# A change to a kernel

A Trainium2 kernel in Tile. Each change is traced through the code before it is run; then its result is given, and at the end why.

## The inputs

From the reference program:

~~~python
kernel_name = 'mk_perceiver_d1_seqx_r2_4c6a2c'
~~~

The reference program's inputs, by name, type and shape:

~~~text
x: float32 [2, 512, 512]
ctx_768: float32 [2, 8192, 384]
mask_BxS2_bf1: bool [2, 8192]
L0_xattn_Wq: float32 [512, 512]
L0_xattn_Wk: float32 [384, 512]
L0_xattn_Wv: float32 [384, 512]
L0_xattn_Wo: float32 [512, 512]
L0_attn_Wq_amp: float32 [512, 512]
L0_attn_Wk_amp: float32 [512, 512]
L0_attn_Wq_phi: float32 [512, 512]
L0_attn_Wk_phi: float32 [512, 512]
L0_attn_Wv: float32 [512, 512]
L0_attn_Wo: float32 [512, 512]
L0_attn_score_log_scale: float32 [16]
L0_ffn_w_router: float32 [512, 16]
L0_ffn_w_fc: float32 [16, 512, 256]
L0_ffn_w_gate: float32 [16, 512, 256]
L0_ffn_w_proj: float32 [16, 256, 512]
~~~

## The kernel

This version passes the check below. Parts that the changes do not touch are left out, as marked.

~~~python
import math
from contextlib import ExitStack
import numpy as np
import concourse.bass as bass
import concourse.tile as tile
from concourse import mybir
from concourse.masks import make_identity
from concourse._compat import with_exitstack
F32 = mybir.dt.float32
I32 = mybir.dt.int32
U8 = mybir.dt.uint8
BF16 = mybir.dt.bfloat16
AF = mybir.ActivationFunctionType
ALU = mybir.AluOpType
AX = mybir.AxisListType
PSUM = bass.MemoryType.PSUM
P = 128
B, S, D = 2, 512, 512
H, HD = 16, 32
NT = B * S // P
TB = S // P
ND = D // P
M, CD = 8192, 384
NC = CD // P
CH = 1024
NCH = M // CH
NKT = CH // P
NPAIR = H // 2
NG = H // 4
E, CAP, FF = 16, 64, 256
NF = FF // P
BIG = 2.0**100
LN_EPS = 1e-5
PI_LO = 3.1415925
@with_exitstack
def perceiver_kernel(ctx: ExitStack, tc: tile.TileContext, a, out: bass.AP):
    nc = tc.nc
    const = ctx.enter_context(tc.tile_pool(name="const", bufs=1))
    ident = const.tile([P, P], F32, name="ident")
    make_identity(nc, ident)
    identb = const.tile([P, P], BF16, name="identb")
    nc.vector.tensor_copy(identb, ident)
    ones = const.tile([P, P], F32, name="ones")
    nc.gpsimd.memset(ones, 1.0)
    iota_p_i = const.tile([P, 1], I32, name="iota_p_i")
    nc.gpsimd.iota(iota_p_i, pattern=[[0, 1]], base=0, channel_multiplier=1)
    iota_p = const.tile([P, 1], F32, name="iota_p")
    nc.vector.tensor_copy(iota_p, iota_p_i)
    dram = ctx.enter_context(tc.tile_pool(name="dram", bufs=1, space=bass.MemoryType.DRAM))
    normed = dram.tile([B * S, D], F32, name="normed")
    results = [dram.tile([E * CAP, D], F32, name=f"results_{b}") for b in range(B)]
    max_parts = [const.tile([P, TB, 4, HD], BF16, name=f"parts_{i}") for i in range(2)]
    big = ctx.enter_context(tc.tile_pool(name="big", bufs=10))
    mid = ctx.enter_context(tc.tile_pool(name="mid", bufs=22))
    def b8(name, shape=(P, ND, S)):
        return big.tile(list(shape), F32, tag="b8", name=name)
    def m4(name, shape=(P, 2, S)):
        return mid.tile(list(shape), F32, tag="m4", name=name)
    xs = const.tile([P, NT, D], F32, name="xs")
    x_in = a["x"].rearrange("b (t p) d -> p (b t) d", p=P)
    def inv_sqrt(pool, y, v, tag):
        shape = list(v.shape)
        t = pool.tile(shape, F32, tag=f"{tag}_t", name=f"{tag}_t")
        nc.scalar.activation(t, v, AF.Sqrt)
        nc.vector.reciprocal(y, t)
        nc.vector.tensor_tensor(t, y, y, ALU.mult)
        nc.vector.tensor_tensor(t, t, v, ALU.mult)
        nc.vector.tensor_scalar(t, t, -0.5, 1.5, ALU.mult, ALU.add)
        nc.vector.tensor_tensor(y, y, t, ALU.mult)
    lnp = ctx.enter_context(tc.tile_pool(name="ln", bufs=2))
    eps = const.tile([P, 1], F32, name="eps")
    nc.gpsimd.memset(eps, LN_EPS)
    def norm_pieces(b, keep=None, aside=False):
        pool = lnp
# ... lines 75 to 77 left out
        def stats(i):
            st = pool.tile([P, 6], F32, tag="ln_st", name="ln_st")
            nc.vector.bn_stats(st, xs[:, b * TB + i, :])
# ... lines 81 to 84 left out
        def normed(i):
            if keep is not None:
                xn = keep[:, i, :]
            elif i % 2 == 0:
                tiles.pair = m4("ln_xn", (P, 2, D))
                xn = tiles.pair[:, 0, :]
            else:
                xn = tiles.pair[:, 1, :]
            nc.vector.tensor_scalar(
                xn, xs[:, b * TB + i, :], mv[:, i, 0:1], rstd[:, i : i + 1], ALU.subtract, ALU.mult
            )
            tiles.append(xn)
        less = pool.tile([P, TB], F32, tag="ln_less", name="ln_less")
        t = pool.tile([P, TB], F32, tag="ln_t2", name="ln_t2")
        def newton():
# ... lines 100 to 102 left out
            nc.gpsimd.tensor_scalar(t, t, -0.5, 1.5, ALU.mult, ALU.add)
# ... lines 104 to 106 left out
        def normed_aside(i):
            if keep is not None:
                tiles.append(keep[:, i, :])
            else:
                if i % 2 == 0:
                    tiles.pair = m4("ln_xn", (P, 2, D))
                tiles.append(tiles.pair[:, i % 2, :])
            nc.scalar.activation(
                tiles[-1], xs[:, b * TB + i, :], AF.Identity, bias=less[:, i : i + 1], scale=rstd[:, i : i + 1]
# ... lines 116 to 119 left out
        def scale_of(lo, hi):
            some = slice(lo, hi)
# ... lines 122 to 126 left out
            nc.vector.tensor_scalar(t[:, some], t[:, some], -0.5, 1.5, ALU.mult, ALU.add)
            nc.vector.tensor_tensor(rstd[:, some], rstd[:, some], t[:, some], ALU.mult)
        def scaled(i):
# ... lines 130 to 133 left out
            tiles.append(keep[:, i, :])
            nc.scalar.activation(
                tiles[-1], xs[:, b * TB + i, :], AF.Identity, bias=less[:, i : i + 1], scale=rstd[:, i : i + 1]
# ... lines 137 to 139 left out
        if aside:
            pieces += [
                lambda: nc.gpsimd.tensor_scalar(v, mv[:, :, 1], LN_EPS, None, ALU.add),
# ... lines 143 to 154 left out
    def turn(ps, pstag, src, dst, copy):
        pt = ps.tile([P, 4, P], F32, tag=pstag, name="pt")
        for c in range(4):
            nc.tensor.transpose(pt[:, c, :], src[:, c * P : (c + 1) * P], ident)
        copy(dst, pt)
    def by_chunk(t):
        return [t[:, c, :] for c in range(ND)]
    class Ring:
        def __init__(self, pool):
            self.pool, self.n = pool, 0
        def __call__(self, at=None):
            if at is None:
                at, self.n = self.n, self.n + 1
            return self.pool.tile([P, S], F32, tag=f"s{at % 8}", name="s")
        def tile(self, shape, *_, **__):
            t = self()
            return t if len(shape) == 2 else t.rearrange("p (a b) -> p a b", a=shape[1])
    def columns(out, lhsT, rhs, start, stop):
        for j in range(4):
            q = slice(j * HD, (j + 1) * HD)
            nc.tensor.matmul(out[q], lhsT[:, q], rhs, start=start, stop=stop)
    def cross_attention(tail):
        with ExitStack() as st:
            wp = st.enter_context(tc.tile_pool(name="xa_w", bufs=1))
            sm = st.enter_context(tc.tile_pool(name="xa_sm", bufs=2))
            bank = Ring(st.enter_context(tc.tile_pool(name="xa_ps", bufs=1, space=PSUM)))
            class Bank:
                def __init__(self, bank):
                    self.bank = bank
                def tile(self, shape, *_, **__):
                    return self.bank if len(shape) == 2 else self.bank.rearrange("p (a b) -> p a b", a=shape[1])
            chunks = [(b, c) for b in range(B) for c in range(NCH)]
            steps = [(i, g) for i in range(len(chunks)) for g in range(NG)]
            ctx_tiles, mask_tiles, bias_tiles, v_tiles, k_tiles = {}, {}, {}, {}, {}
            def load_chunk(i, pieces=1):
                b, c = chunks[i]
                t = [m4("ctx", (P, CH)) for j in range(NC)]
# ... lines 192 to 194 left out
                nc.sync.dma_start(m8, row.to_broadcast([P, CH]))
                for hf in range(pieces):
                    at = slice(hf * CH // pieces, (hf + 1) * CH // pieces)
# ... lines 198 to 200 left out
            wkv = [m4("wkv", (P, 2, D)) for _ in range(NC)]
            wk, wv = ([wkv[j // 2][:, j % 2, :] for j in range(n, n + NC)] for n in (0, NC))
            wo = b8("wo")
            q_tiles = {(b, u): m4("qT") for b in range(B) for u in range(2)}
            acc = [m4("acc") for g in range(NG)]
# ... lines 206 to 211 left out
            cms = [[wp.tile([P, TB, 4, 3], F32, name=f"cm_{g}_{i}") for i in range(2)] for g in range(NG)]
            plus = wp.tile([P, P], BF16, name="plus")
            minus = wp.tile([P, P], BF16, name="minus")
# ... lines 215 to 218 left out
            kmul = wp.tile([P, B], F32, name="kmul")
            kadd = wp.tile([P, B], F32, name="kadd")
            kf = wp.tile([P, NG, B], F32, name="kf")
            def prepare(qp):
                for i in range(TB):
                    nc.sync.dma_start(xs[:, i, :], x_in[:, i, :])
                mc8 = qp.tile([P, B, M // P], U8, name="mc8")
                nc.scalar.dma_start(mc8, a["mask_BxS2_bf1"].rearrange("b (p n) -> p b n", p=P))
                wq = b8("wq")
# ... lines 228 to 233 left out
                nc.sync.dma_start(xs[:, TB:, :], x_in[:, TB:, :])
# ... lines 235 to 238 left out
                left = qp.tile([P, M // P], F32, name="left")
                nc.vector.tensor_copy(left, left_i)
                is_bias = qp.tile([P, 1], F32, name="is_bias")
                eq = qp.tile([P, 1], F32, name="is_row")
                for j in range(4):
                    nc.vector.tensor_scalar(eq if j else is_bias, iota_p, 32.0 * j + 3.0, None, ALU.is_equal)
                    if j:
                        nc.vector.tensor_tensor(is_bias, is_bias, eq, ALU.add)
                nc.vector.tensor_scalar(eq, is_bias, -1.0, None, ALU.add)
# ... lines 248 to 250 left out
                val = qp.tile([P, B, M // P], F32, name="val")
                vm = qp.tile([P, B], F32, name="vm")
                pieces[0]()
                nc.vector.tensor_tensor(val, left.unsqueeze(1).to_broadcast([P, B, M // P]), mc8, ALU.mult)
                nc.vector.tensor_reduce(vm, val, AX.X, ALU.max)
                pm = bank()
                nc.tensor.transpose(pm[:B, :P], vm, ident)
                pieces[1]()
                vb = qp.tile([B, 1], F32, name="vb")
                nc.vector.tensor_reduce(vb, pm[:B, :P], AX.X, ALU.max)
                dg = qp.tile([B, B], F32, name="dg")
                nc.vector.tensor_scalar(dg, ident[:B, :B], vb, None, ALU.mult)
                pf = bank()
                nc.tensor.matmul(pf[:, :B], ones[:B, :], dg, start=True, stop=True)
                pieces[2]()
                first = qp.tile([P, B], F32, name="first")
                nc.vector.tensor_scalar(first, pf[:, :B], -1.0, float(M), ALU.mult, ALU.add)
                nc.vector.tensor_scalar_min(first, first, M - 1.0)
                at = qp.tile([P, B], F32, name="at")
                nc.vector.tensor_scalar(at, first, rows, None, ALU.add)
                at_i = [qp.tile([P, 1], I32, name=f"at_{i}") for i in range(NC * B)]
                cf1 = [qp.tile([P, 1], F32, name=f"cf_{i}") for i in range(NC * B)]
                cf = qp.tile([P, NC, B], F32, name="cf")
                table = a["ctxT"].rearrange("b c (k o) -> (b c k) o", o=1)
                for b in range(B):
                    for c in range(NC):
                        i = c * B + b
                        nc.vector.tensor_scalar(at_i[i], at[:, b : b + 1], float((b * CD + c * P) * M), None, ALU.add)
                        nc.gpsimd.indirect_dma_start(
                            out=cf1[i],
                            out_offset=None,
                            in_=table,
                            in_offset=bass.IndirectOffsetOnAxis(ap=at_i[i], axis=0),
                        )
                anyb = qp.tile([P, B], F32, name="anyb")
                nc.vector.tensor_scalar_min(anyb, pf[:, :B], 1.0)
                nc.vector.tensor_scalar(kmul, anyb, is_bias, BIG, ALU.mult, ALU.mult)
                nc.vector.tensor_scalar(kadd, kmul, -1.0, eq, ALU.mult, ALU.add)
                xnT = [b8("xnT") for _ in range(B)]
                def turned(b, tiles, i):
                    turn(Bank(bank()), "j", tiles[i], xnT[b][:, :, i * P : (i + 1) * P], nc.scalar.copy)
                def query(b, g):
# ... lines 293 to 295 left out
                    nc.scalar.mul(qT(b, g, slice(0, P), slice(0, S)), pq, HD**-0.5)
                def first_keys(b):
                    for c in range(NC):
                        nc.vector.tensor_copy(cf[:, c, b : b + 1], cf1[c * B + b])
                    pk = bank()
                    for g in range(NG):
                        for c in range(NC):
                            columns(
                                pk[:, g : g + 1],
# ... lines 305 to 309 left out
                    nc.vector.tensor_copy(kf[:, :, b], pk[:, :NG])
# ... lines 311 to 318 left out
                more = {("q", b, g): lambda b=b, g=g: query(b, g) for b in range(B) for g in range(NG)}
# ... lines 320 to 322 left out
            def make_bias(i):
                t = sm.tile([P, CH], BF16, tag="mb", name="mb")
                b = chunks[i][0]
                nc.gpsimd.tensor_scalar(
                    t, mask_tiles[i], kmul[:, b : b + 1], kadd[:, b : b + 1], ALU.mult, ALU.add
                )
                bias_tiles[i] = t
            def k_half(n, hf, bank):
                i, g = steps[n]
                b, t = chunks[i][0], ctx_tiles[i]
                if hf == 0:
                    k_tiles[n] = m4("k", (P, CH))
                k = k_tiles[n]
                keys = slice(hf * S, (hf + 1) * S)
                def part(j):
                    columns(bank, wk[j][:, g * P : (g + 1) * P], t[j][:, keys], j == 0, j == NC - 1)
                    if j == NC - 1:
                        nc.vector.scalar_tensor_tensor(
                            k[:, keys], bank, kf[:, g, b : b + 1], mask_tiles[i][:, keys], ALU.subtract, ALU.mult
                        )
                return part
            def v_tile(i, kt, bank):
                if kt == 0:
                    v_tiles[i] = [b8("v", (P, NKT // 2, D)) for _ in range(2)]
                v, t = v_tiles[i][kt // (NKT // 2)], ctx_tiles[i]
                def part(j):
                    columns(bank, t[j][:, kt * P : (kt + 1) * P], wv[j], j == 0, j == NC - 1)
                    if j == NC - 1:
                        nc.scalar.copy(v[:, kt % (NKT // 2), :], bank)
                return part
            def score_max(s, n, idx, j):
                i, g = steps[n]
                qt, hf = idx // 2, idx % 2
                r = slice(j * HD, (j + 1) * HD)
                nc.tensor.matmul(
                    s,
                    qT(chunks[i][0], g, r, slice(qt * P, (qt + 1) * P)),
                    k_tiles[n][r, hf * S : (hf + 1) * S],
# ... lines 361 to 363 left out
            def score_exp(s, n, kt, j):
                i, g = steps[n]
                keys = slice(kt * P, (kt + 1) * P)
                r = slice(j * HD, (j + 1) * HD)
                nc.tensor.matmul(s, k_tiles[n][r, keys], qT(chunks[i][0], g, r, slice(0, S)), start=True, stop=False)
            def heads_max(n, idx, ss):
# ... lines 370 to 373 left out
                for j in range(4):
                    nc.vector.tensor_reduce(cms[g][chunks[i][1] % 2][:, qt, j : j + 1, hf], ss[j], AX.X, ALU.max)
            def heads_exp(n, kt, rows, e, ss):
                i = steps[n][0]
                keys = slice(kt * P, (kt + 1) * P)
                for j in range(4):
                    score_exp(ss[j], n, kt, j)
                for j in range(4):
                    r4 = slice(j * HD, j * HD + 4)
# ... lines 383 to 385 left out
            def running_max(n):
# ... lines 387 to 390 left out
                nc.vector.tensor_reduce(m, cm if c else cm[:, :, :, 0:2], AX.X, ALU.max)
# ... lines 392 to 394 left out
                nc.gpsimd.tensor_tensor(rest, m, pt[:, :, :, 0], ALU.subtract)
                nc.gpsimd.tensor_copy(pt[:, :, :, 1], rest)
                nc.gpsimd.tensor_tensor(pt[:, :, :, 2], rest, pt[:, :, :, 1], ALU.subtract)
            def max_rows(n, pr):
                for qt in range(TB):
                    at = slice(qt * P, (qt + 1) * P)
                    columns(pr[:, at], parts[n % 2][:, qt].rearrange("p h d -> p (h d)"), identb, True, True)
                rows = sm.tile([P, S], BF16, tag="rows", name="rows", bufs=6)
                nc.scalar.copy(rows, pr)
                return rows
            def values(tiles, av):
                for x, (n, kt, e) in enumerate(tiles):
# ... lines 407 to 417 left out
            def add_to(n, k, src, new, at=slice(0, S)):
# ... lines 419 to 422 left out
                else:
                    nc.vector.tensor_tensor(dst, dst, src, ALU.add)
            def shrink(n, old, new, pa):
# ... lines 426 to 429 left out
                nc.vector.tensor_tensor(acc[g], acc[g], pa.unsqueeze(1).to_broadcast([P, 2, S]), ALU.mult)
# ... lines 431 to 436 left out
            def inverse(g, qt):
                at = slice(qt * P, (qt + 1) * P)
                nc.vector.reciprocal(acc[g][:, 1, at], acc[g][:, 1, at])
            def divide(g, qt, old=None, eng=nc.gpsimd):
                at = slice(qt * P, (qt + 1) * P)
                t = (old or acc)[g]
                eng.tensor_tensor(t[:, 0, at], t[:, 0, at], t[:, 1, at], ALU.mult)
            def finish_tile(b, acc, qt, po, after=None):
                for c in range(ND):
                    columns(po, acc[c][:, 0, qt * P : (qt + 1) * P], wo[:, c, :], c == 0, c == ND - 1)
                nc.vector.tensor_tensor(xs[:, b * TB + qt, :], xs[:, b * TB + qt, :], po, ALU.add)
# ... lines 448 to 452 left out
            with tc.tile_pool(name="xa_q", bufs=1) as qp:
# ... lines 454 to 481 left out
                for t in range(LEAD):
                    heads_max(t // NKT, t % NKT, [bank() for _ in range(4)])
# ... lines 484 to 500 left out
            for n, (i, g) in enumerate(steps):
# ... lines 502 to 509 left out
                if b > 0 and c == 0 and g == 0:
                    ending, acc[0] = list(acc), m4("acc")
                es = b8("es")
                more, fill_dve = tail(n - len(steps))
                fill += more
                for kt in range(NKT):
                    t = n * NKT + kt
                    e = b8("e")
# ... lines 518 to 523 left out
                    if kt % 2 == 0:
# ... lines 525 to 527 left out
                        if kt in (2, 4) and n > 0:
                            half = kt // 2 - 1
                            add_sums(n - 1, sums, slice(half * S // 2, (half + 1) * S // 2), free.pop(0))
                        if kt == 6 and n + 1 < len(steps):
                            rows[n + 1] = max_rows(n + 1, free.pop(0))
                    else:
# ... lines 534 to 543 left out
                        if ending:
                            for qt in {(0, 5): [0], (0, 7): [1, 2], (1, 1): [3]}.get((g, kt), []):
# ... lines 546 to 552 left out
                    waiting.append((n, kt, e))
# ... lines 554 to 557 left out
                    elif lead:
                        nc.gpsimd.tensor_tensor(es, first if kt == 1 else es, e, ALU.add)
                    else:
                        for eng, u in ((nc.gpsimd, slice(0, 2)), (nc.vector, slice(2, 4))):
                            eng.tensor_tensor(es[:, u], (first if kt == 1 else es)[:, u], e[:, u], ALU.add)
                    if n > 0 and 2 <= kt < 6 and chunks[steps[n - 1][0]][1] == NCH - 1:
                        inverse(steps[n - 1][1], kt - 2)
                        if not ending:
                            divide(steps[n - 1][1], kt - 2)
                    if fill_dve:
                        fill_dve.pop(0)()
                    if kt == 3 and n + 1 < len(steps):
                        running_max(n + 1)
                    if kt == 5 and g == 1 and i + 1 < len(chunks):
                        make_bias(i + 1)
                sums = es
            values(waiting, bank())
            add_sums(len(steps) - 1, sums, slice(0, S), bank())
            assert not fill
            for qt in range(TB):
                inverse(NG - 1, qt)
                divide(NG - 1, qt, eng=nc.vector)
            return lambda ring, after: [finish_tile(B - 1, acc, qt, ring(), after) for qt in range(TB)]
    class Mixture:
        pass
# ... lines 583 to 588 stand in the diff
        nc.sync.dma_start(g, a["L0_ffn_w_gate"][e].rearrange("(c p) f -> p c f", p=P))
        f = m4("wf", (P, ND, FF))
        nc.sync.dma_start(f, a["L0_ffn_w_fc"][e].rearrange("(c p) f -> p c f", p=P))
        o = m4("wp", (P, NF, D))
        nc.sync.dma_start(o, a["L0_ffn_w_proj"][e].rearrange("(c p) d -> p c d", p=P))
        loaded[e] = g, f, o
    def mixture_tables(wp):
        mo.wp = wp
        mo.wr = wp.tile([P, ND, E], F32, name="wr")
        nc.sync.dma_start(mo.wr, a["L0_ffn_w_router"].rearrange("(c p) e -> p c e", p=P))
        def iota(name, shape, pattern, base=0, mult=0):
            i = wp.tile(shape, I32, name=f"{name}_i")
            nc.gpsimd.iota(i, pattern=pattern, base=base, channel_multiplier=mult)
            t = wp.tile(shape, F32, name=name)
            nc.vector.tensor_copy(t, i)
            return t
        mo.falling = iota("falling", [P, E], [[-1, E]], base=E)
        mo.place = iota("place", [P, CAP], [[1, CAP]])
# ... lines 607 to 612 stand in the diff
            in_=ones,
            pattern=[[1, P]],
            compare_op=ALU.is_gt,
            fill=0.0,
            base=0,
            channel_multiplier=-1,
        )
    def at_row(ap):
        return bass.IndirectOffsetOnAxis(ap=ap, axis=0)
    def route(b, ps, pstag, ps1, split=False):
        wp = mo.wp
        def tile(name, shape, dt=F32):
            kept = name in ("pk", "get")
            return wp.tile(shape, dt, tag=f"{name}_{b}" if kept else name.split("_")[0], name=f"{name}_{b}")
        xn = b8("xn", (P, TB, D))
        tiles, pieces = norm_pieces(b, xn, aside=not split)
        if not split:
            pieces[TB : TB + 3] = [lambda three=pieces[TB : TB + 3]: [f() for f in three]]
        mxnT = b8("mxnT")
        def stored(i):
            t = b * TB + i
            nc.sync.dma_start(normed[t * P : (t + 1) * P, :], tiles[i])
        def turned(i):
            turn(ps, pstag, tiles[i], mxnT[:, :, i * P : (i + 1) * P], nc.scalar.copy)
        def over_e(t):
            return t.unsqueeze(2).to_broadcast([P, TB, E])
        def over_t(t):
            return t.unsqueeze(1).to_broadcast([P, TB, E])
        d, pr = tile("d", [P, TB, E]), tile("pr", [P, TB, E])
        mx, sr = tile("mx", [P, 2, TB]), tile("sr", [P, TB])
        oh = tile("oh", [P, 2, TB, E])
        pk[b] = tile("pk", [P, 2, TB])
        banks = {}
        def router(tiles=range(TB)):
            if "pl" not in banks:
                banks["pl"] = ps1.tile([P, TB, P], F32, tag="j", name="pl")
            for i in tiles:
                for c in range(ND):
                    nc.tensor.matmul(
                        banks["pl"][:, i, :E],
                        mxnT[:, c, i * P : (i + 1) * P],
                        mo.wr[:, c, :],
# ... lines 655 to 657 left out
        def first(k, equal):
            fm = tile(f"fm_{k}", [P, TB])
            nc.vector.tensor_reduce(fm, equal, AX.X, ALU.max)
            nc.vector.tensor_tensor(oh[:, k], equal, over_e(fm), ALU.is_equal)
        def top_first():
            pl = banks["pl"][:, :, :E]
            nc.vector.tensor_reduce(mx[:, 0], pl, AX.X, ALU.max)
            nc.vector.tensor_tensor(d, pl, over_e(mx[:, 0]), ALU.subtract)
            nc.scalar.activation(pr, d, AF.Exp)
            eq = tile("eq_0", [P, TB, E])
            nc.vector.scalar_tensor_tensor(eq, d, 0.0, over_t(mo.falling), ALU.is_equal, ALU.mult)
            first(0, eq)
        def top_second():
            nc.vector.scalar_tensor_tensor(d, oh[:, 0], -4.0, pr, ALU.mult, ALU.add)
            nc.vector.tensor_reduce(mx[:, 1], d, AX.X, ALU.max)
            eq = tile("eq_1", [P, TB, E])
            nc.vector.tensor_tensor(eq, d, over_e(mx[:, 1]), ALU.is_equal)
            nc.vector.tensor_tensor(eq, eq, over_t(mo.falling), ALU.mult)
            first(1, eq)
        def probabilities():
            nc.vector.tensor_reduce(sr, pr, AX.X, ALU.add)
            nc.vector.tensor_reduce(pk[b][:, 0], pr, AX.X, ALU.max)
            nc.vector.reciprocal(sr, sr)
# ... lines 681 to 687 stand in the diff
            pp = banks["pp"][:, : 2 * TB * E].rearrange("p (k t e) -> p k t e", k=2, t=TB)
            nc.tensor.matmul(pp[:, k], mo.before, oh[:, k], start=(k == 0), stop=False)
            for i in range(1, TB):
                nc.tensor.matmul(pp[:, k, i:], ones, oh[:, k, : TB - i], start=False, stop=(i == TB - 1))
            if k == 0:
                for i in range(TB):
                    nc.tensor.matmul(
                        pp[:, 1], ones, oh[:, 0, i : i + 1, :].to_broadcast([P, TB, E]), start=(i == 0), stop=False
                    )
        def ranked():
            pp = banks["pp"][:, : 2 * TB * E].rearrange("p (k t e) -> p k t e", k=2, t=TB)
            both, rank = tile("from", [P, 2, TB, E]), tile("rank", [P, 2, TB, E])
            numbers = mo.number[:, b * TB : (b + 1) * TB].unsqueeze(1).unsqueeze(3).to_broadcast([P, 2, TB, E])
            nc.vector.tensor_tensor(whose, oh, numbers, ALU.mult)
            nc.vector.tensor_tensor(
                both, oh, mo.first_slot.unsqueeze(1).unsqueeze(1).to_broadcast([P, 2, TB, E]), ALU.mult
            )
            nc.vector.tensor_tensor(rank, pp, oh, ALU.mult)
            nc.vector.tensor_reduce(pos, rank, AX.X, ALU.add)
            for k in range(2):
                nc.vector.tensor_tensor(
                    hit[:, k],
                    pos[:, k].unsqueeze(2).to_broadcast([P, TB, CAP]),
                    mo.place.unsqueeze(1).to_broadcast([P, TB, CAP]),
                    ALU.is_equal,
                )
            nc.vector.tensor_reduce(slot, both, AX.X, ALU.add)
        def numbered():
            bank = ps1.tile([P, S], F32, tag="j", name="pn")
            at = slice(b * CAP, (b + 1) * CAP)
            for k in range(2):
                for i in range(TB):
                    nc.tensor.matmul(
                        bank[at, :E], hit[:, k, i, :], whose[:, k, i, :], start=(k + i == 0), stop=(k * i == TB - 1)
                    )
            nc.vector.tensor_scalar(mo.token[at, :], bank[at, :E], 1.0, -1.0, ALU.max, ALU.add)
# ... lines 724 to 729 stand in the diff
            top_first,
            lambda: (counted(0), top_second()),
            lambda: counted(1),
# ... lines 733 to 738 stand in the diff
            for i in range(TB):
                output(i)
                tiles.stats(i)
                between(i)
                if i == last - 1:
                    tiles.scale_of(0, last)
                    for j in range(last):
                        tiles.scaled(j)
                        stored(j)
            turn(ps, pstag, tiles[0], mxnT[:, :, :P], nc.scalar.copy)
            tiles.scale_of(last, TB)
            for j in range(1, last):
                turned(j)
            tiles.normed(last)
            stored(last)
            router(range(2))
            def halves(dst, src):
                nc.scalar.copy(dst[:, :2], src[:, :2])
                nc.vector.tensor_copy(dst[:, 2:], src[:, 2:])
            turn(ps, pstag, tiles[last], mxnT[:, :, last * P :], halves)
# ... lines 759 to 763 left out
    def fetch(e):
        q, i = divmod(e, NQ)
        if i == 0:
            gx.append(b8("gx", (P, NQ, D)))
        nc.gpsimd.indirect_dma_start(
            out=gx[q][:, i, :], out_offset=None, in_=normed, in_offset=at_row(mo.token[:, e : e + 1])
        )
    def experts():
        with ExitStack() as st:
            sm = st.enter_context(tc.tile_pool(name="mo_sm", bufs=2))
            ps = st.enter_context(tc.tile_pool(name="mo_ps", bufs=2, space=PSUM))
            def turned_tile(e):
                q, i = divmod(e, NQ)
                bT = sm.tile([P, ND, P], F32, tag="bT", name="bT", bufs=3)
                turn(ps, "t", gx[q][:, i, :], bT, nc.vector.tensor_copy)
                return bT
            def expand(e, bT):
                wg, wf, _ = loaded[e]
                ph = ps.tile([P, 2, NF, P], F32, tag="a", name="ph")
                for j, w in enumerate((wg, wf)):
                    for f in range(NF):
                        for c in range(ND):
                            nc.tensor.matmul(
                                ph[:, j, f, :],
                                w[:, c, f * P : (f + 1) * P],
                                bT[:, c, :],
                                start=(c == 0),
                                stop=(c == ND - 1),
                            )
                hT = sm.tile([P, NF, P], F32, tag="hT", name="hT")
                nc.scalar.activation(hT, ph[:, 0], AF.Sigmoid)
                nc.vector.tensor_tensor(hT, hT, ph[:, 0], ALU.mult)
                nc.vector.tensor_tensor(hT, hT, ph[:, 1], ALU.mult)
                return hT
            def contract(e, hT):
                wpj = loaded.pop(e)[2]
                po = ps.tile([P, D], F32, tag="o", name="po2")
                for f in range(NF):
# ... lines 802 to 811 stand in the diff
                hT = expand(e, turned.pop(e))
                if e + 2 < E:
                    turned[e + 2] = turned_tile(e + 2)
                if before_h is not None:
# ... lines 816 to 834 stand in the diff
    PAIRS = [(i, u) for i in range(2) for u in range(2)]
    xnT, cs, sn, amp, us, ws, vals, oT = {}, {}, {}, {}, {}, {}, {}, {}
    relu = []
    def weight(n, whole):
        w = a[n].rearrange("(c p) d -> p c d", p=P)
        if whole:
            t = b8(f"w_{n}")
            nc.sync.dma_start(t, w)
            return by_chunk(t)
        ts = [m4(f"w_{n}", (P, 2, D)) for _ in range(2)]
        for i, t in enumerate(ts):
            nc.sync.dma_start(t, w[:, 2 * i : 2 * i + 2, :])
        return [ts[c // 2][:, c % 2, :] for c in range(ND)]
    def channels(pz, w, g, xT):
        for c in range(ND):
            columns(pz, w[c][:, g * P : (g + 1) * P], xT[:, c, :], c == 0, c == ND - 1)
    def amplitude_out(b, i, g, pz):
        u, k = divmod(g, 2)
        if k == 0:
            amp[b, i, u], us[b, i, u] = m4("amp"), m4("u")
# ... lines 855 to 864 left out
    def xattn_tail(k):
        def phase(i, g, pool):
            pz = pool.tile([P, S])
            if g % 2 == 0:
                cs[0, i, g // 2] = m4("phi")
            channels(pz, sa.wphi[i], g, xnT[0])
            nc.vector.tensor_copy(cs[0, i, g // 2][:, g % 2, :], pz)
        def amplitude(i, g, pool):
            pz = pool.tile([P, S])
# ... lines 874 to 884 left out
        if k == -NG:
            xnT[0] = b8("sxnT")
            sa.wphi = [weight("wq_phiT", True), weight("wk_phiT", False)]
            return [
                lambda pool, i=i: turn(pool, "j", sa.tiles[i], xnT[0][:, :, i * P : (i + 1) * P], nc.scalar.copy)
# ... lines 890 to 901 left out
    def sa_tables():
# ... lines 903 to 909 left out
        nc.sync.dma_start(hsc, a["L0_attn_score_log_scale"].unsqueeze(0).to_broadcast([P, H]))
        in_quad = const.tile([P, 4], F32, name="in_quad")
        nc.vector.tensor_reduce(in_quad, ident.rearrange("p (j r) -> p j r", r=HD), AX.X, ALU.add)
        in_row = const.tile([P, HD], F32, name="in_row")
        nc.vector.tensor_reduce(in_row, ident.rearrange("p (j r) -> p r j", r=HD), AX.X, ALU.add)
        EDGE = 3 * HD
# ... lines 916 to 921 left out
        for j in range(4):
            own = sa.later[j * HD : (j + 1) * HD, EDGE : EDGE + HD]
            nc.gpsimd.affine_select(
                out=own,
                in_=own,
# ... lines 927 to 937 left out
        for j in range(4):
            q = slice(j * HD, (j + 1) * HD)
            nc.vector.tensor_scalar_mul(mine[q, :], hsc[q, 4 * j : 4 * j + 4], HD**-0.5)
        for i in range(2):
            nc.vector.tensor_copy(sa.to_row[:, i, 4 * i : 4 * i + 4], in_quad)
            nc.vector.tensor_copy(sa.back[:, i], in_row[:, 4 * i : 4 * i + 4].unsqueeze(2).to_broadcast([P, 4, HD]))
        nc.vector.tensor_tensor(sa.back[:, 0], sa.back[:, 0], mine.unsqueeze(2).to_broadcast([P, 4, HD]), ALU.mult)
    def self_attention(finish_cross, mo_w):
        with ExitStack() as st:
            wp = st.enter_context(tc.tile_pool(name="sa_w", bufs=1))
            sm = st.enter_context(tc.tile_pool(name="sa_sm", bufs=2))
            bank = Ring(st.enter_context(tc.tile_pool(name="sa_ps", bufs=1, space=PSUM)))
            def value(b, i, copy):
                if i == 0:
                    vals[b] = b8("v", (P, TB, D))
# ... lines 953 to 955 left out
                copy(vals[b][:, i, :], pv)
            def log_a(b, p):
                w, u, z = m4("w"), us.pop((b, *p)), amp[b, *p]
                if b:
                    nc.scalar.add(w, u, 1.0)
                else:
                    nc.vector.tensor_scalar_add(w, u, 1.0)
                nc.vector.scalar_tensor_tensor(u, w, -1.0, u, ALU.add, ALU.subtract)
                nc.vector.tensor_tensor(z, z, u, ALU.subtract)
# ... lines 965 to 967 left out
            def log_b(b, p):
                nc.vector.tensor_tensor(amp[b, *p], amp[b, *p], ws[b, *p], ALU.add)
                nc.scalar.activation(ws[b, *p], amp[b, *p], AF.Square)
            def root(b):
# ... lines 972 to 981 left out
                w = wp.tile([P, 2, S], F32, tag="rms", name="rms")
                v, t = w[:, 0, :], w[:, 1, :]
                nc.vector.tensor_scalar(v, pq, 1.0 / HD, 1e-6, ALU.mult, ALU.add)
                y = wp.tile([P, S], F32, tag="rs", name="rs")
                nc.scalar.activation(t, v, AF.Ln)
                nc.scalar.activation(y, t, AF.Exp, scale=-0.5)
                def newton():
                    nc.vector.tensor_tensor(t, y, y, ALU.mult)
                    nc.vector.tensor_tensor(t, t, v, ALU.mult)
                    nc.vector.tensor_scalar(t, t, -0.5, 1.5, ALU.mult, ALU.add)
                    nc.vector.tensor_tensor(y, y, t, ALU.mult)
                return y, newton
            def phases(b, pairs, between=None):
                for p in pairs:
                    sn[b, *p] = m4("sn")
# ... lines 997 to 999 left out
                for p in pairs:
                    nc.scalar.activation(cs[b, *p], cs[b, *p], AF.Abs)
                for p in pairs:
                    nc.scalar.activation(cs[b, *p], cs[b, *p], AF.Sin, scale=-math.pi, bias=sa.half_pi)
            def raw_phase(b, i, u):
                cs[b, i, u] = m4("phi")
                for k in range(2):
                    pz = bank()
                    channels(pz, sa.wphi[i], 2 * u + k, xnT[b])
                    nc.scalar.copy(cs[b, i, u][:, k, :], pz)
            def combine(b, rs, i, u):
                z = amp[b, i, u]
                for k in range(2):
                    pb = bank()
                    q = slice((2 * u + k) * HD, (2 * u + k + 1) * HD)
# ... lines 1015 to 1018 left out
            def product(ss, b, g, own, lhs_at, other, rhs_at, at):
                for n, f in enumerate((cs, sn)):
                    for j in range(4):
                        r = slice(j * HD, (j + 1) * HD)
                        nc.tensor.matmul(
                            ss[j][:, at],
                            f[b, own, g // 2][r, g % 2, lhs_at],
# ... lines 1026 to 1029 left out
            def masked(ss, at, mask):
                for n in range(4):
                    for j in range(4):
                        r, c = slice(j * HD, (j + 1) * HD), slice((3 - n) * HD, (7 - n) * HD)
# ... lines 1034 to 1037 left out
            def score_max(b, n):
# ... lines 1039 to 1042 left out
                ss = [bank() for _ in range(4)]
                if x < 2:
                    qt = 3 - x
                    w = (qt + 1) * P
                    product(ss, b, g, 0, slice(qt * P, w), 1, slice(0, w), slice(0, w))
                    masked(ss, slice(qt * P, w), sa.later)
                    for j, s in enumerate(ss):
                        nc.vector.tensor_reduce(cm[:, qt, j : j + 1], s[:, :w], AX.X, ALU.max)
                else:
                    product(ss, b, g, 0, slice(P, 2 * P), 1, slice(0, 2 * P), slice(0, 2 * P))
                    masked(ss, slice(P, 2 * P), sa.later)
                    product(ss, b, g, 0, slice(0, P), 1, slice(0, P), slice(2 * P, 3 * P))
                    masked(ss, slice(2 * P, 3 * P), sa.later)
                    for j, s in enumerate(ss):
                        nc.vector.tensor_reduce(cm[:, 1, j : j + 1], s[:, : 2 * P], AX.X, ALU.max)
                        nc.vector.tensor_reduce(cm[:, 0, j : j + 1], s[:, 2 * P : 3 * P], AX.X, ALU.max)
                    split(g, top.pop(g))
            def split(n, cm):
# ... lines 1061 to 1063 left out
                nc.gpsimd.tensor_tensor(rest, cm, pt[:, :, :, 0], ALU.subtract)
                nc.gpsimd.tensor_copy(pt[:, :, :, 1], rest)
                nc.gpsimd.tensor_tensor(pt[:, :, :, 2], rest, pt[:, :, :, 1], ALU.subtract)
            def max_rows(n):
                pr = bank()
                for qt in range(TB):
                    at = slice(qt * P, (qt + 1) * P)
                    columns(pr[:, at], max_parts[n % 2][:, qt].rearrange("p h d -> p (h d)"), identb, True, True)
                rows = sm.tile([P, S], BF16, tag="rows", name="rows")
                nc.scalar.copy(rows, pr)
                return rows
            held = []
            def score_exp(b, g, x, rows, e):
# ... lines 1077 to 1080 left out
                for kt in ([0], [1], [2, 3])[x]:
                    at = slice(w, w + S - kt * P)
                    product(ss, b, g, 1, slice(kt * P, (kt + 1) * P), 0, slice(kt * P, S), at)
                    for j in range(4):
                        q = slice(j * HD, j * HD + 3)
# ... lines 1086 to 1089 left out
                for own in ([e[:, :, 0:P]] if x < 2 else [e[:, :, 0:P], e[:, :, 2 * P : 3 * P]]):
                    nc.gpsimd.affine_select(
                        out=own,
                        in_=own,
# ... lines 1094 to 1109 left out
            def first_maxima(b, *between):
                oT[b] = b8("soT")
# ... lines 1112 to 1115 left out
            def attend(b, fill):
# ... lines 1117 to 1120 left out
                for g in range(NG):
                    e0, e1, e23 = b8("e0"), b8("e1"), b8("e23")
# ... lines 1123 to 1152 left out
                    rec = sm.tile([P, S], F32, tag="srec", name="srec", bufs=1)
                    nc.vector.transpose(rec, pa)
                    few = sm.tile([P, S // HD], F32, tag="few", name="few")
                    nc.vector.reciprocal(few, rec.rearrange("p (n c) -> p n c", c=HD)[:, :, 0])
                    wide = sm.tile([P, S], F32, tag="wide", name="wide", bufs=1)
                    nc.vector.transpose(wide, few.unsqueeze(2).to_broadcast([P, S // HD, HD]))
                    nc.vector.tensor_tensor(oT[b][:, g, :], av, wide, ALU.mult)
                assert not fill, fill
            def output(b, i):
                po = bank()
                for c in range(ND):
                    columns(po, oT[b][:, c, i * P : (i + 1) * P], sa.wo[c], c == 0, c == ND - 1)
                nc.vector.tensor_tensor(xs[:, b * TB + i, :], xs[:, b * TB + i, :], po, ALU.add)
            def amplitude(b, i, g):
                pz = bank()
                channels(pz, sa.wamp[i], g, xnT[b])
                relu.append(amplitude_out(b, i, g, pz))
# ... lines 1170 to 1179 left out
            phases(0, PAIRS, lambda: [value(0, i, nc.scalar.copy) for i in range(2)])
# ... lines 1181 to 1183 left out
            xnT[1] = b8("sxnT")
# ... lines 1185 to 1197 left out
            for i in range(2, TB):
                value(0, i, nc.scalar.copy)
            for i in range(TB):
                turn(bank, "j", norm[i], xnT[1][:, :, i * P : (i + 1) * P], nc.scalar.copy)
# ... lines 1202 to 1219 left out
            def put(*at):
                *at, f = at
                fill.setdefault(tuple(at), []).append(f)
# ... lines 1223 to 1230 left out
            copy = nc.vector.tensor_copy
            for i in range(2):
                put(2, i, later(value, 1, i, copy))
                put(2, i, lambda i=i: [log_b(1, p) for p in PAIRS[2 * i : 2 * i + 2]])
                put(3, i, later(value, 1, 2 + i, copy))
# ... lines 1236 to 1238 left out
            put(2, "act", roots)
            def load_wo():
                sa.wo = weight("woT", False)
            put(2, 2, load_wo)
            put(3, 0, "rows", lambda: sa.newton())
            for i in range(2):
                put(3, i + 1, "rows", lambda i=i: combine(1, sa.rs, i, 0))
            put(3, "act", later(phases, 1, [PAIRS[1], PAIRS[3]]))
            attend(0, fill)
            first_maxima(1, *(lambda i=i: output(0, i) for i in range(4)))
            for e in range(3):
                load(e)
            pieces = route(0, bank, "j", bank)
            for i in range(2):
                put(0, i, "rows", lambda i=i: combine(1, sa.rs, i, 1))
            for at, n in (
                ((0, 0), 2),
                ((0, 1), 2),
                ((0, "act"), 1),
                ((1, 0), 1),
# ... lines 1259 to 1269 stand in the diff
                pieces = pieces[n:]
            attend(1, fill)
            assert not pieces
            in_line = route(1, bank, "j", bank, split=True)
            in_line(lambda i: output(1, i), lambda i: load(3 + i) if i < 3 else None)
            for e in range(E):
                fetch(e)
    finish_cross = cross_attention(xattn_tail)
    with tc.tile_pool(name="mo_w", bufs=1) as mo_w:
        self_attention(finish_cross, mo_w)
        experts()
def kernel(**inputs):
    import concourse.bacc as _bacc
    import concourse.tile as _tile
    from concourse.bass_utils import run_bass_kernel_spmd as _run
    given = {k: np.asarray(v) for k, v in inputs.items()}
    given["ctxT"] = given.pop("ctx_768").transpose(0, 2, 1)
    for new, old in (
        ("wq_ampT", "Wq_amp"),
        ("wk_ampT", "Wk_amp"),
# ... lines 1290 to 1304 left out
    out = nc.dram_tensor("out_0_dram", (B, S, D), F32, kind="ExternalOutput").ap()
# ... lines 1306 to 1308 left out
    return r.results[0]["out_0_dram"]
~~~

## The check

Each version is built for the chip and then run in the instruction-level simulator with its race detector on. The run must end, and the outputs must be finite and agree with the reference within bounds. A version can fail by a data race, a semaphore race, a deadlock, NaN or inf, wrong values, a read of memory that it has not written, or a refusal by the build. The simulator fills memory that was never written with NaN and refuses most reads of bytes that still belong to an earlier tile. Tile gives a tile its slot at its first write; tiles of one tag take their slots in the order in which the code first writes them, while other ready work may be reordered; a deadlock over slots is found when the kernel is built.

## Change 1, to the kernel above

~~~diff
--- before.py
+++ after.py
@@ -583,6 +583,8 @@
     mo = Mixture()
     NBUF = 6
     NQ = 4
+    LATE = 2
+    EARLY = E - LATE
     loaded, pk, get, gx = {}, {}, {}, []
     def load(e):
         g = m4("wg", (P, ND, FF))
@@ -607,6 +609,8 @@
         mo.number = iota("number", [P, NT], [[P, NT]], base=1, mult=1)
         mo.token = wp.tile([P, E], I32, name="token")
         mo.first_slot = iota("first_slot", [P, E], [[CAP, E]])
+        nc.vector.memset(mo.first_slot[:, EARLY:], 0.0)
+        mo.late = wp.tile([P, LATE, S], F32, name="late")
         mo.before = wp.tile([P, P], F32, name="before")
         nc.gpsimd.affine_select(
             out=mo.before,
@@ -681,7 +685,8 @@
             nc.vector.tensor_tensor(pk[b][:, 0], pk[b][:, 0], sr, ALU.mult)
             nc.vector.tensor_tensor(pk[b][:, 1], mx[:, 1], sr, ALU.mult)
         pos, slot = tile("pos", [P, 2, TB]), tile("slot", [P, 2, TB])
-        hit, whose = m4("hit", (P, 2, TB, CAP)), tile("whose", [P, 2, TB, E])
+        spare = m4("hit", (P, 2, 2, TB, CAP))
+        hit, whose = spare[:, 0], tile("whose", [P, 2, TB, E])
         def counted(k):
             if k == 0:
                 banks["pp"] = ps1.tile([P, S], F32, tag="j", name="pp")
@@ -724,6 +729,33 @@
             nc.vector.tensor_scalar_min(pos, pos, CAP - 1.0)
             get[b] = tile("get", [P, 2, TB], I32)
             nc.vector.tensor_tensor(get[b], slot, pos, ALU.add)
+        def late_weights():
+            of_late = oh[:, :, :, EARLY:]
+            coef, left = tile("coef", [P, 2, TB, LATE]), tile("left", [P, 2, TB])
+            nc.vector.tensor_tensor(coef, of_late, pk[b].unsqueeze(3).to_broadcast([P, 2, TB, LATE]), ALU.mult)
+            nc.vector.tensor_reduce(left, coef, AX.X, ALU.add)
+            for k in range(2):
+                nc.vector.tensor_tensor(
+                    hit[:, k],
+                    pos[:, k].unsqueeze(2).to_broadcast([P, TB, CAP]),
+                    mo.place.unsqueeze(1).to_broadcast([P, TB, CAP]),
+                    ALU.is_equal,
+                )
+            for x in range(LATE):
+                own = spare[:, 1 - x]
+                for k in range(2):
+                    nc.vector.tensor_tensor(
+                        own[:, k], hit[:, k], coef[:, k, :, x].unsqueeze(2).to_broadcast([P, TB, CAP]), ALU.mult
+                    )
+                nc.vector.tensor_tensor(own[:, 0], own[:, 0], own[:, 1], ALU.add)
+            nc.vector.tensor_tensor(pk[b], pk[b], left, ALU.subtract)
+        def late_turned():
+            at = slice(b * CAP, (b + 1) * CAP)
+            for x in range(LATE):
+                bank = ps1.tile([P, S], F32, tag="j", name="pw")
+                for i in range(TB):
+                    nc.tensor.transpose(bank[at, i * P : (i + 1) * P], spare[:, 1 - x, 0, i, :], ident)
+                nc.scalar.copy(mo.late[at, x, :], bank[at, :])
         pieces[5:] = [lambda f=f, i=i: (f(), stored(i)) for i, f in enumerate(pieces[5:])]
         pieces += [lambda i=i: turned(i) for i in range(TB)]
         found = [
@@ -733,6 +765,8 @@
             ranked,
             numbered,
             probabilities,
+            late_weights,
+            late_turned,
         ]
         def in_line(output, between):
             last = TB - 1
@@ -802,10 +836,24 @@
                     nc.tensor.matmul(po, hT[:, f, :], wpj[:, f, :], start=(f == 0), stop=(f == NF - 1))
                 res = sm.tile([P, D], F32, tag="res", name="res")
                 nc.scalar.copy(res, po)
+                if e >= EARLY:
+                    return late_res.append(res)
                 for b in range(B):
-                    nc.scalar.dma_start(
+                    (nc.sync if e == EARLY - 1 and b else nc.scalar).dma_start(
                         results[b][e * CAP : (e + 1) * CAP, :], res[b * CAP : (b + 1) * CAP, :]
                     )
+            late_res, pairs = [], {}
+            in_turn = [(b, i) for i in range(TB) for b in range(B)]
+            def gather():
+                for b, i in in_turn:
+                    pairs[b, i] = m4("r", (P, 2, D))
+                    for k in range(2):
+                        nc.gpsimd.indirect_dma_start(
+                            out=pairs[b, i][:, k, :],
+                            out_offset=None,
+                            in_=results[b],
+                            in_offset=at_row(get[b][:, k, i : i + 1]),
+                        )
             turned = {0: turned_tile(0), 1: turned_tile(1)}
             before_h = None
             for e in range(E):
@@ -816,19 +864,37 @@
                     contract(e - 1, before_h)
                     if e - 1 + NBUF < E:
                         load(e - 1 + NBUF)
+                    if e == EARLY:
+                        gather()
                 before_h = hT
             contract(E - 1, before_h)
-            for b in range(B):
-                for i in range(TB):
+            def late_products(i):
+                po = [ps.tile([P, D], F32, tag="ot"[i % 2], name="po3") for _ in range(B)]
+                for x in range(LATE):
+                    for b in range(B):
+                        at = slice(b * CAP, (b + 1) * CAP)
+                        nc.tensor.matmul(
+                            po[b],
+                            mo.late[at, x, i * P : (i + 1) * P],
+                            late_res[x][at, :],
+                            start=(x == 0),
+                            stop=(x == LATE - 1),
+                        )
+                return po
+            def weighted_sum(b, i):
+                y = xs[:, b * TB + i, :]
+                for k in range(2):
+                    r = pairs[b, i][:, k, :]
+                    nc.vector.scalar_tensor_tensor(y, r, pk[b][:, k, i : i + 1], y, ALU.mult, ALU.add)
+            weighted_sum(*in_turn[0])
+            for i in range(TB):
+                for b, po in enumerate(late_products(i)):
                     y = xs[:, b * TB + i, :]
-                    pair = m4("r", (P, 2, D))
-                    for k in range(2):
-                        r = pair[:, k, :]
-                        nc.gpsimd.indirect_dma_start(
-                            out=r, out_offset=None, in_=results[b], in_offset=at_row(get[b][:, k, i : i + 1])
-                        )
-                        nc.vector.scalar_tensor_tensor(y, r, pk[b][:, k, i : i + 1], y, ALU.mult, ALU.add)
-                    nc.sync.dma_start(out[b, i * P : (i + 1) * P, :], y)
+                    nc.vector.tensor_tensor(y, y, po, ALU.add)
+                for b in range(B):
+                    if i + b > 0:
+                        weighted_sum(b, i)
+                    nc.sync.dma_start(out[b, i * P : (i + 1) * P, :], xs[:, b * TB + i, :])
     class SelfAttention:
         pass
     sa = SelfAttention()
@@ -1259,11 +1325,11 @@
                 ((1, 1), 2),
                 ((1, 2), 1),
                 ((2, 0), 2),
-                ((2, 1), 2),
-                ((2, 2), 1),
-                ((3, 0), 2),
+                ((2, 1), 3),
+                ((2, 2), 2),
+                ((3, 0), 3),
                 ((3, 1), 2),
-                ((3, 2), 2),
+                ((3, 2), 1),
             ):
                 for f in pieces[:n]:
                     put(*at, f)
~~~

### Trace

1. The diff, hunk by hunk.
- Constants: `LATE = 2`, `EARLY = 14`.
- `mixture_tables`: a memset of `mo.first_slot[:, 14:]` to 0, and a new `mo.late`, [P, 2, 512] F32 in pool `mo_w`.
- `route`: `spare = m4("hit", (P, 2, 2, TB, CAP))`, with `hit` its first half.
- `late_weights`: new tiles `coef` and `left` in `mo_w`, and writes to `hit`, `spare` and `pk[b]`.
- `late_turned`: two ring banks, tag `j` ignored by the Ring, copied to `mo.late`.
- `found` grows from 6 to 8 entries.
- `contract`: experts 14 and 15 keep `res` in `late_res`; one store of expert 13 goes to the sync queue.
- `gather`: eight `m4("r")` tiles and 16 indirect DMAs, issued at `e == EARLY`.
- Tail: `late_products` into PSUM tags `o` and `t`, then `weighted_sum` and the output stores.
- Fill table: new piece counts.

2. Is the arithmetic of the late experts whole? For a choice of expert 14 or 15, `both` picks 0 from `first_slot`, so `get` is `pos`, a row of expert 0 between 0 and 63. Those rows are stored by `contract(0)`. `left` sums `oh * pk` over two columns of a one-hot row, so it is exactly `pk` or 0, and `pk - left` is exactly 0 for a late choice. The gathered row then adds nothing.

3. Does recomputing `hit` agree with the clamped position? `numbered` ends with `nc.vector.tensor_scalar_min(pos, pos, CAP - 1.0)`, and `late_weights` follows it in `found`. An overflowing token therefore hits place 63, as `get` would have read.

4. Does the in-place use of `spare` lose data? For x = 0, `own = spare[:, 1]`, from `hit * coef[..0]`. For x = 1, `own = spare[:, 0]` is `hit` itself, multiplied in place as its last use. `late_turned` reads `spare[:, 1 - x, 0]`, the same halves. The size is 2*2*4*64*4 = 4096 bytes, the same as an `m4` slot.

5. Are the transposes legal? Input [128, 64] F32 gives output [64, 128] F32 at `bank[at, ...]`, partitions 0 or 64, four of them filling one 2 KiB bank. ScalarE reads `bank[at, :]` and writes `mo.late[at, x, :]` on the same partitions. Nothing accumulates across them.

6. Do the piece counts match? Old: 2+2+1+1+2+1+2+2+1+2+2+2 = 20. New: 2+2+1+1+2+1+2+3+2+3+2+1 = 22, which is 20 plus the two entries. Taking 4 stats, 1 merged, 4 normed, 4 turned and a router before `found`, the router moves to (2, 1), `top_first` and `counted(0)` to (2, 2), and `ranked` to (3, 0). `pp` now lives across (2, 2) to (3, 0), a gap that `pl` crossed before. `pl` crosses (2, 1) to (2, 2); the banks allocated there sit in omitted lines of `attend`, so that gap cannot be counted.

7. Can `gather` stall over slots? `gather()` follows `contract(13)`, so all stores to `results` precede it in code and each DRAM read depends on them. The `m4` tag has 22 slots. At that point loads for all 16 experts have been written; experts 14 and 15 hold at most 6 slots, and 8 `r` tiles make 14. Old `hit` tiles are released after `late_turned`. The readers of the 8 tiles come later, but no later `m4` tile needs their slots.

8. Do `late_res` and the PSUM tags fit? `res` has two slots; experts 14 and 15 take both and no third is written. `late_products` uses tags `o` and `t`, two slots each; i = 0 takes two of `o`, i = 1 two of `t`, and i = 2 waits for the adds of i = 0, which stand earlier in code. The matmul has K = 64 at partitions 0 or 64 on both operands, N = 512, one bank. `po` for b = 0 and b = 1 are separate tiles, so the two row tiles write different banks.

9. Does `mo.late` have room? It adds 4096 bytes per partition to a pool open through `self_attention` and `experts`. `coef` is 2*4*2*4 = 64 bytes and `left` is 32, in total 4192. The Trainium skill's SBUF page gives 224 KiB less 16 KiB of descriptor scratch, about 208 KiB or 212,992 bytes. The existing load is close, so it is added up.

10. Pools open for the whole kernel, printed tiles only:
- `big`: 10 * 8192 = 81,920. `mid`: 22 * 4096 = 90,112. Sum 172,032.
- `const`: `xs` 16,384; `ident` 512; `identb` 256; `ones` 512; `parts` 2 * 1024; `iota_p_i`, `iota_p`, `eps`, `in_quad` 32 each after padding; `in_row` 128. Sum 19,968.
- `ln`: three printed small tags, 2 * 3 * 32 = 192.
Running total 192,192.

11. Self-attention pools, opened inside `mo_w`:
- `sa_w`: `rms` 4096, `rs` 2048.
- `sa_sm`: `rows` 2 * 1024, `srec` 2048, `wide` 2048, `few` 2 * 64.
Sum 12,416, running total 204,608.

12. `mo_w` before the change:
- Tables: `wr` 256, `falling` 128 with its integer twin, `place` 512, `number` 64, `token` 64, `first_slot` 128, `before` 512. Sum 1664.
- Route: `d` 256, `pr` 256, `mx` 32, `sr` 32, `oh` 512, `fm` 32, `eq` 256, `pk` 64, `pos` 32, `slot` 32, `whose` 512, `from` 512, `rank` 512, `get` 64. Sum 3104.
Running total 209,376. This leaves about 3,450 bytes under about 212,800 before any omitted tile.

13. With the change: 209,376 + 4192 = 213,568, over about 212,800 by about 750 bytes. Tiles used in the printed code but created in omitted lines, among them `sa.back` (two blocks of 4*32), `sa.later` (at least 224 columns), `sa.to_row` and `hsc`, only add to it. At F32, `sa.back` alone is 1024 bytes. No pool is reduced by the diff, and `hit` already held a 4096-byte slot, so nothing is given back. The code that sets up the builder is omitted, so a smaller scratch cannot be excluded; the old total, less than one `m4` slot below the line, agrees with the stated limit.

14. Does the expert phase escape? `mo_sm` has `bT` 3 * 2048, `hT` 2 * 1024 and `res` 2 * 2048, 12,288 bytes, in place of 12,416. The total is 213,440, also above the line.

15. Weighing. The dataflow closes: zeroed weights, clamped hits, slots and banks all follow. The one open order question is the `pl` bank across (2, 1) to (2, 2). The space total is independent of any schedule and is met first, at allocation. The forecast is that the build refuses the kernel for lack of SBUF space, with the exact usable size as the main doubt.

Verdict before the run: the build refuses it (chance of passing: 36 in 100).

### Result

The version was refused by the build.

~~~text
ValueError: Not enough space for pool "sa_sm" with 6.4375 kb per partition, max_allocated=0 in MemoryType.SB. There was 2.625 kb per partition left
  Pool allocated at kernel.py:1014
  line 1373, in kernel: perceiver_kernel(tc, aps, out)
~~~

## Why change 1 failed

Another version passed the same check. Against the failing version:

~~~diff
--- before.py
+++ after.py
@@ -29,6 +29,8 @@
 NG = H // 4
 E, CAP, FF = 16, 64, 256
 NF = FF // P
+LATE = 2
+EARLY = E - LATE
 BIG = 2.0**100
 LN_EPS = 1e-5
 PI_LO = 3.1415925
@@ -48,7 +50,7 @@
     nc.vector.tensor_copy(iota_p, iota_p_i)
     dram = ctx.enter_context(tc.tile_pool(name="dram", bufs=1, space=bass.MemoryType.DRAM))
     normed = dram.tile([B * S, D], F32, name="normed")
-    results = [dram.tile([E * CAP, D], F32, name=f"results_{b}") for b in range(B)]
+    results = [dram.tile([EARLY * CAP, D], F32, name=f"results_{b}") for b in range(B)]
     max_parts = [const.tile([P, TB, 4, HD], BF16, name=f"parts_{i}") for i in range(2)]
     big = ctx.enter_context(tc.tile_pool(name="big", bufs=10))
     mid = ctx.enter_context(tc.tile_pool(name="mid", bufs=22))
@@ -583,8 +585,6 @@
     mo = Mixture()
     NBUF = 6
     NQ = 4
-    LATE = 2
-    EARLY = E - LATE
     loaded, pk, get, gx = {}, {}, {}, []
     def load(e):
         g = m4("wg", (P, ND, FF))
@@ -610,7 +610,6 @@
         mo.token = wp.tile([P, E], I32, name="token")
         mo.first_slot = iota("first_slot", [P, E], [[CAP, E]])
         nc.vector.memset(mo.first_slot[:, EARLY:], 0.0)
-        mo.late = wp.tile([P, LATE, S], F32, name="late")
         mo.before = wp.tile([P, P], F32, name="before")
         nc.gpsimd.affine_select(
             out=mo.before,
@@ -751,10 +750,14 @@
             nc.vector.tensor_tensor(pk[b], pk[b], left, ALU.subtract)
         def late_turned():
             at = slice(b * CAP, (b + 1) * CAP)
+            if b == 0:
+                mo.late = b8("late", (P, LATE, S))
             for x in range(LATE):
                 bank = ps1.tile([P, S], F32, tag="j", name="pw")
                 for i in range(TB):
-                    nc.tensor.transpose(bank[at, i * P : (i + 1) * P], spare[:, 1 - x, 0, i, :], ident)
+                    nc.tensor.matmul(
+                        bank[at, i * P : (i + 1) * P], spare[:, 1 - x, 0, i, :], ident, start=True, stop=True
+                    )
                 nc.scalar.copy(mo.late[at, x, :], bank[at, :])
         pieces[5:] = [lambda f=f, i=i: (f(), stored(i)) for i, f in enumerate(pieces[5:])]
         pieces += [lambda i=i: turned(i) for i in range(TB)]
~~~

The cause is `mo.late = wp.tile([P, LATE, S], F32, name="late")`. It takes 2 × 512 × 4 = 4096 bytes per partition in pool `mo_w`, which stays open through `self_attention`. The tags `coef` (64 bytes) and `left` (32) bring the growth to 4192.

When `sm = st.enter_context(tc.tile_pool(name="sa_sm", bufs=2))` comes to be placed, it needs 6.4375 KiB = 6592 bytes, and 2.625 KiB = 2688 remain. The shortfall is 3904 bytes. Without the 4192 bytes, 6880 would have been free, so the kernel before the change fitted by 288 bytes. Nothing in the change gave space back in `mo_w`: `spare` fills the `m4` slot that `hit` already held.

The rule comes from the message: a pool must fit in what the open pools leave.

The repair deletes the `wp.tile` line and writes `mo.late = b8("late", (P, LATE, S))` inside `late_turned` when `b == 0`. That borrows one of the ten existing 8192-byte `b8` slots, so `mo_w` grows by only 96 bytes and about 192 remain. This cures the fault, since the bytes are really no longer requested. The change from `transpose` to `matmul` in the same hunk frees no SBUF.

On a chip. The build refuses this version, so no program exists and nothing reaches a chip.

The trace in hindsight. The forecast was right, and by the right cause: steps 9 to 13 found the 4192 added bytes and a total over the limit. Recounted, every number holds. One detail of step 3 is wrong: `numbered` ends with the add into `get[b]`, which stands just after the `tensor_scalar_min`; `pos` is still clamped before `late_weights`, so the step's conclusion stands.

The excess of about 750 bytes in step 13 came from printed tiles only and was stated as a minimum; the message gives 3904. Step 11 counted 6272 bytes for `sa_sm`, and the message has 6592, so 320 lie in omitted tiles. Steps 12 and 13 also rested on the skill's figure of about 208 KiB. The result settles the doubt in step 15 about usable size in favour of refusal.

Step 14 (`mo_sm`), the `pl` bank in step 6 and the legality of the transposes in step 5 were not run in this version.

To carry over. When a change adds a kilobyte-sized tile to a pool that stays open while later pools are opened, sum every open pool in bytes per partition at each later pool's opening. Check too whether a slot of an existing tag could hold the tile.
